# A change to a kernel

A Trainium2 kernel in raw Bass. Each change is traced through the code before it is run; then its result is given, and at the end why.

## The inputs

From the reference program:

~~~python
kernel_name = 'mk_hybrid_d1_jaxref_r4_4eb8dd'
~~~

The reference program's inputs, by name, type and shape:

~~~text
L0_attn_a_x: float32 [4, 1024, 256]
L0_attn_a_Wq: float32 [256, 256]
L0_attn_a_Wk: float32 [256, 256]
L0_attn_a_Wv: float32 [256, 256]
L0_attn_a_Wo: float32 [256, 256]
L0_attn_b_w_qkv: float32 [768, 256]
L0_attn_b_w_fc: float32 [256, 256]
L0_attn_b_b_fc: float32 [256]
L0_attn_b_gamma: float32 [256]
L0_attn_b_beta: float32 [256]
L0_ffn_norm_scale: float32 [256]
L0_ffn_gate_w: float32 [256, 8]
L0_ffn_gate_b: float32 [8]
L0_ffn_mlp1_w: float32 [8, 256, 1024]
L0_ffn_mlp1_b: float32 [8, 1024]
L0_ffn_mlp2_w: float32 [8, 512, 256]
L0_ffn_mlp2_b: float32 [8, 256]
~~~

## The kernel

This version passes the check below. Parts that the changes do not touch are left out, as marked.

~~~python
from contextlib import ExitStack
import concourse.bass as bass
from concourse import mybir
F32 = mybir.dt.float32
BF16 = mybir.dt.bfloat16
I32 = mybir.dt.int32
ALU = mybir.AluOpType
ACT = mybir.ActivationFunctionType
AX = mybir.AxisListType
P = 128
B, S, D = 4, 1024, 256
T = B * S
NT = T // P
KD = D // P
EPS = 1e-5
H, DK = 16, 16
HG = 4
U = B * H // HG
QB = S // P
PAD = 32
NEG = -1e30
Q_PART = (0, 0, 0, 1, 1, 2)
K_PART = (0, 1, 2, 0, 1, 0)
Q_RUNS = ((0, 0, 3), (3, 1, 2), (5, 2, 1))
ROWS = len(Q_PART) * DK
MROWS = 3
E, I = 8, 512
KI = I // P
LIMIT, ALPHA = 7.0, 1.702
MT = 2 * T // P + E
SLOTS = MT * P
def paired(eng, count, body, lead=1):
    pairs = count // 2
    for i in range(lead):
        for s in range(2):
            body(2 * i + s, s, i == 0, i == pairs - 1)
    if pairs > lead + 1:
        with eng.Fori(lead, pairs - 1, 1) as i:
            for s in range(2):
                body(2 * i + s, s, False, False)
    for s in range(2):
        body(count - 2 + s, s, False, True)
# ... lines 43 to 50 left out
class Mem:
    def __init__(self, nc, ctx, tag="", spent=None, whole=None):
        self.nc, self.ctx, self.tag, self.spent, self.whole = nc, ctx, tag, spent, whole
    def sb(self, name, shape, dt=F32):
        return self.ctx.enter_context(self.nc.sbuf_tensor(self.tag + name, shape, dt))
    def ps(self, name, shape, dt=F32):
        return self.ctx.enter_context(self.nc.psum_tensor(self.tag + name, shape, dt))
    def sem(self, name):
        s = self.ctx.enter_context(self.nc.semaphore(self.tag + name))
        if self.spent is not None:
            assert s.num not in [t.num for t in self.spent], "a spent semaphore is used again"
            self.spent.append(s)
        return s
    def pool_dma_sem(self, name):
        return self.whole.enter_context(self.nc.semaphore(self.tag + name))
def project_qkv(nc, mem, g, x_dram, qk_dram, v_dram):
# ... lines 67 to 73 left out
    part = mem.sb("part", [P, 2, 3, 512], BF16)
# ... lines 75 to 80 left out
    w_in = mem.sem("w_in")
    x_in = [mem.sem(f"x_in{s}") for s in range(2)]
    stats_done, mv_done, std_done, rstd_done = (mem.sem(s) for s in ("stats_d", "mv_d", "std_d", "rstd_d"))
# ... lines 84 to 89 left out
    with nc.Block() as block:
# ... lines 91 to 129 left out
        def _(pool):
            pool.memset(vpad[:, :, :, :, DK:PAD], 0.0).then_inc(pad_done, 1)
            pool.wait_ge(pad_done, 1)
            pool.memset(vpad[:, :, :, :, DK:DK + 1], 1.0).then_inc(pad_done, 1)
            def step(c, s, first, last):
                for m in range(4):
                    slot = m % 2
                    pool.wait_ge(mid_done, 4 * c + m + 1)
                    pool.tensor_tensor(part[:, slot, 2], rest[:, slot], part[:, slot, 1],
                                       ALU.subtract).then_inc(lo_done, 1)
            paired(pool, CH, step)
        @block.scalar
        def _(act):
            def root(c, s):
                act.wait_ge(mv_done, c + 1)
                act.activation(std[:, s, :], mv[:, s, :, 1], ACT.Sqrt, bias=g["eps"][:, :]).then_inc(std_done, 1)
            root(0, 0)
            def step(c, s, first, last):
                act.wait_ge(t_done, c + 1)
                act.copy(nT[:, s, 1, :], p_t[:, 1, :]).then_inc(nT1_done, 1)
                for m in range(4):
# ... lines 151 to 154 left out
                    act.copy(part[:, slot, 0], p_qk[:, slot, :]).then_inc(hi_done, 1)
                    act.wait_ge(rest_done, 4 * c + m + 1)
                    act.copy(part[:, slot, 1], rest[:, slot]).then_inc(mid_done, 1)
# ... lines 158 to 167 left out
        def _(dve):
            def statistics(c, s):
                for t in range(4):
                    last = dve.bn_stats(stats[:, t, :], tile_of(g["X"], c * 4 + t))
# ... lines 172 to 176 left out
            def inverse(c, s):
                dve.wait_ge(std_done, c + 1)
# ... lines 179 to 182 left out
                    last = dve.tensor_scalar(n[:, s, t, :], tile_of(g["X"], c * 4 + t), mv[:, s, t, 0:1],
                                             rstd[:, s, t:t + 1], ALU.subtract, ALU.mult)
# ... lines 185 to 191 left out
            def step(c, s, first, last):
# ... lines 193 to 199 left out
                for m in range(4):
# ... lines 201 to 206 left out
                    dve.tensor_tensor(rest[:, slot], p_qk[:, slot, :], part[:, slot, 0],
                                      ALU.subtract).then_inc(rest_done, 1)
# ... lines 209 to 223 left out
        def _(pe):
            pe.wait_ge(w_in, 48)
# ... lines 226 to 253 left out
def sn_items():
# ... lines 255 to 267 left out
                items.append(([(h, qb, 512, w, j * w) for j, h in enumerate(hs)], hs, w, qb + 4))
            else:
                for h in hs:
                    items.append(([(h, qb, 512, w, 0)], (h,), w, qb + 4))
# ... lines 272 to 278 stand in the diff
    steps = [(kb, h) for kb in range(4) for h in range(HG)] + [(kb, h) for kb in range(4, QB) for h in (0, 2)]
    NS = len(steps)
    ends = [max(i for i, st in enumerate(steps) if st[0] == kb) + 1 for kb in range(QB)]
    LOADS = 16 * 2 * len(Q_RUNS)
    Kst = mem.sb("Kst", [P, 3, HG, S], BF16)
# ... lines 284 to 294 left out
    p_mT = p_sn[0:MROWS * HG * QB, MT_ITEM % 2, :].bitcast(BF16)[:, 4 * P:5 * P]
    kq_in, v_in, m_in, ones_done = (mem.sem(s) for s in ("kq_in", "v_in", "m_in", "ones_d"))
    sn_done, sn_read, mx_step, mp_done = (mem.sem(s) for s in ("sn_d", "sn_r", "mx_step", "mp_d"))
    mr_done, mT_done = (mem.sem(s) for s in ("mr_d", "mT_d"))
# ... lines 299 to 304 stand in the diff
        @block.sync
        def _(sp):
            def load(u, s):
                for c, r, n in Q_RUNS:
                    k_part = qk_dram[1, bass.ds(u, 1), 0:n * DK, :, :].rearrange("u p h t -> p (u h t)")
                    q_part = qk_dram[0, bass.ds(u, 1), r * DK:(r + 1) * DK, :, :].rearrange("u d h t -> u d (h t)")
                    sp.dma_start(Kst[c * DK:(c + n) * DK, s, :, :].rearrange("p h t -> p (h t)"), k_part
# ... lines 312 to 314 left out
            def load_v(u, s):
                sp.dma_start(Vst[:, s], v_dram[bass.ds(u, 1), :, :].rearrange("u (k p) d -> p (u k) d", p=P)
# ... lines 317 to 329 left out
            def step(u, s):
                if not (isinstance(u, int) and u >= U - 2):
                    if is_first(u):
                        sp.wait_ge(kq_in, LOADS * 2)
                    else:
                        sp.wait_ge(st_done, NS * u)
                    sp.nop(nofuse=True)
# ... lines 337 to 339 left out
                    sp.nop(nofuse=True)
                    sp.wait_ge(v_in, 16 * (u + 2))
                    sp.nop(nofuse=True)
# ... lines 343 to 352 stand in the diff
                    diag = Pt[:, kb % 2, :, kb * P:(kb + 1) * P]
                    pool.nop(nofuse=True)
                    pool.affine_select(out=diag, in_=diag, compare_op=ALU.is_ge, fill=0.0, base=0,
                                       pattern=[[0, HG], [1, P]], channel_multiplier=-1).then_inc(mask_done, 1)
# ... lines 357 to 362 stand in the diff
                    act.wait_ge(o_out[c], 16 * u)
                act.copy(OT[:, c, :], p_o[:, c, :]).then_inc(o_copied[c], 1)
            def store(u, c):
                act.wait_ge(o_copied[c], u + 1)
                act.dma_start(o_dram[bass.ds(u, 1), :, c * 512:(c + 1) * 512].rearrange("u p t -> (u p) t"),
                              OT[:, c, :]).then_inc(o_out[c], 16)
            def step(u, s, first, last):
                for i, (kb, h) in enumerate(steps):
                    act.wait_ge(st_done, NS * u + i + 1)
# ... lines 372 to 395 left out
        def _(dve):
# ... lines 397 to 399 left out
            def maxima(u, s):
                for k, (_, hs, w, place) in enumerate(items):
                    dve.wait_ge(sn_done, NI * u + k + 1)
                    dve.tensor_reduce(mx[:, hs[0]:hs[-1] + 1, place],
                                      p_sn[:, k % 2, 0:w * len(hs)].rearrange("p (h w) -> p h w", w=w),
                                      AX.X, ALU.max).then_inc(sn_read, 1)
# ... lines 406 to 410 left out
                dve.tensor_scalar(mpart[:, 0], mx[:, :, 0:8], -1.0, None, ALU.mult).then_inc(mx_step, 1)
                dve.wait_ge(mx_step, 4 * u + 2)
                dve.scalar_tensor_tensor(out=mrest[:, :, :], in0=mx[:, :, 0:8], scalar=-1.0, in1=mpart[:, 0],
                                         op0=ALU.mult, op1=ALU.subtract).then_inc(mx_step, 1)
                dve.wait_ge(mx_step, 4 * u + 3)
# ... lines 416 to 421 stand in the diff
        def _(pe):
            def scores_by_query(u, s, k):
                segments, hs, w, place = items[k]
# ... lines 425 to 445 left out
            def scores_by_key(u, s, i):
# ... lines 447 to 457 left out
                mm.then_inc(st_done, 1)
# ... lines 459 to 474 left out
            for i, (kb, h) in enumerate(steps):
                work.append(("scores", i, None, (QB - kb) * (1 if kb < 4 else 2)))
                if i + 1 == ends[0]:
                    work += [("values", QB - 1, c, HG * 1) for c in range(1, 2)]
# ... lines 479 to 489 stand in the diff
                left = U - 1 - u if isinstance(u, int) else U
                count = NI if left >= 2 else NI - AHEAD if left == 1 else 0
                for kind, i, c, cost in work:
# ... lines 493 to 499 left out
                    while done < min(count, NI * spent // total):
# ... lines 501 to 511 left out
def tile_of(t, j):
    return t[:, bass.ds(j, 1), :].rearrange("p a d -> p (a d)")
def project_out(nc, mem, g, o_dram):
    W = HG * P
# ... lines 516 to 520 left out
    p_r = mem.ps("p_r", [P, 2, W])
    p_t = mem.ps("p_t", [P, 2, 512])
    p_x = mem.ps("p_x", [P, 2, 512])
    w_in = mem.sem("w_in")
    o_in = [mem.sem(f"o_in{s}") for s in range(2)]
    rows_done, rec_done, on_done, onT_done, t_done, px_done, x_done, st_done = (
        mem.sem(s) for s in ("rows_d", "rec_d", "on_d", "onT_d", "t_d", "px_d", "x_d", "st_d"))
    with nc.Block() as block:
        @block.sync
        def _(sp):
            sp.dma_start(wo[:, :, :], g["WoT"].rearrange("(k p) n -> p k n", p=P)).then_inc(w_in, 16)
            def step(j, s, first, last):
                if not first:
# ... lines 534 to 548 stand in the diff
                                   start=(k == 0), stop=(k == KD - 1))
                mm.then_inc(px_done, 1)
            def step(j, s, first, last):
                pe.wait_ge(o_in[s], 8 * (j - s) + 16)
                if not first:
                    pe.wait_ge(on_done, j - 1)
                for u in range(HG):
# ... lines 556 to 564 stand in the diff
                act.wait_ge(t_done, j + 1)
                act.copy(OnT[:, s, :], p_t[:, s, 0:D]).then_inc(onT_done, 1)
            paired(act, NT, step)
        @block.vector
        def _(dve):
            def add(j, s):
                dve.wait_ge(px_done, j + 1)
# ... lines 572 to 593 stand in the diff
            for j in range(NT):
                dve.bn_aggr(g["mv"][:, j, :], g["st6"][:, j, :])
def route(nc, mem, g, xs_dram):
# ... lines 597 to 601 left out
    inv = mem.sb("inv", [P, 2, NT])
    srep = mem.sb("srep", [P, D])
    gw = mem.sb("gw", [P, KD, E])
# ... lines 605 to 619 left out
    c_in, chain, roots, n_done, t_done, added, tp_done, tT_done, l_done = (
        mem.sem(s) for s in ("c_in", "chain", "roots", "n_d", "t_d", "added", "tp_d", "tT_d", "l_d"))
    diff_done, exp_done, picks_done, counts_done, slots_done = (
        mem.sem(s) for s in ("diff_d", "exp_d", "picks_d", "cnt_d", "slots_d"))
    kept = mem.sem("kept")
    scattered = mem.pool_dma_sem("scattered")
    with nc.Block() as block:
        @block.sync
        def _(sp):
            sp.dma_start(srep[:, :], g["scale"].partition_broadcast(P)).then_inc(c_in, 16)
            sp.dma_start(gb[:, :], g["gate_b"].partition_broadcast(P)).then_inc(c_in, 16)
            sp.dma_start(gw[:, :, :], g["gate_w"].rearrange("(k p) e -> p k e", p=P)).then_inc(c_in, 16)
        @block.scalar
        def _(act):
            for r in range(2):
                act.wait_ge(chain, 1 if r == 0 else 4)
                act.activation(root[:, r, :], var1[:, :], ACT.Sqrt, bias=g["eps"][:, :]).then_inc(roots, 1)
            def step(j, s, first, last):
                act.wait_ge(tp_done, j + 1)
                act.copy(tT[:, s, :], p_t[:, s, 0:D]).then_inc(tT_done, 1)
                act.wait_ge(t_done, j + 1)
                act.copy(tile_of(g["R"], j), t[:, s, :]).then_inc(kept, 1)
            paired(act, NT, step)
            act.wait_ge(diff_done, 1)
            act.activation(diff[:, 1, :], diff[:, 0, :], ACT.Exp).then_inc(exp_done, 1)
        @block.vector
        def _(dve):
            count = [0]
            def link(ins):
                count[0] += 1
                ins.then_inc(chain, 1)
                dve.wait_ge(chain, count[0])
# ... lines 652 to 658 left out
            dve.wait_ge(c_in, 48)
            def step(j, s, first, last):
# ... lines 661 to 664 left out
                dve.tensor_scalar(n[:, s, :], tile_of(g["X"], j), g["mv"][:, bass.ds(j, 1), 0],
                                  inv[:, 0, bass.ds(j, 1)], ALU.subtract, ALU.mult).then_inc(n_done, 1)
                dve.wait_ge(n_done, j + 1)
                dve.scalar_tensor_tensor(out=t[:, s, :], in0=n[:, s, :], scalar=inv[:, 1, bass.ds(j, 1)],
                                         in1=srep[:, :], op0=ALU.mult, op1=ALU.mult).then_inc(t_done, 1)
# ... lines 670 to 684 left out
            dve.tensor_tensor(diff[:, 0, :], best[:, 1, :], best[:, 0, :], ALU.subtract).then_inc(diff_done, 1)
            dve.tensor_tensor(picks[:, :, :], oh[0][:, :, :].rearrange("p i e -> p e i"),
                              oh[1][:, :, :].rearrange("p i e -> p e i"), ALU.add).then_inc(picks_done, 1)
# ... lines 688 to 717 left out
        def _(pe):
            pe.wait_ge(c_in, 48)
# ... lines 720 to 742 left out
        def _(pool):
            def step(j, s, first, last):
                pool.wait_ge(t_done, j + 1)
                x = tile_of(g["X"], j)
                pool.tensor_tensor(x, x, n[:, s, :], ALU.add).then_inc(added, 1)
            paired(pool, NT, step)
            pool.wait_ge(slots_done, 2)
            pool.wait_ge(kept, NT)
            for i in range(NT):
                for r in range(2):
                    pool.indirect_dma_start(out=xs_dram, out_offset=bass.IndirectOffsetOnAxis(
                        ap=g["slot"][:, r, i:i + 1], axis=0), in_=g["R"][:, i, :], in_offset=None
                    ).then_inc(scattered, 16)
            pool.wait_ge(scattered, 32 * NT)
def experts(nc, mem, g, xs_dram, ys_dram):
# ... lines 758 to 770 left out
    xs_in = [mem.sem(f"xs_in{s}") for s in range(2)]
    y_out = [mem.sem(f"y_out{s}") for s in range(2)]
    tp_done, tT_done, g_done, l_done, glu_done, sig_done, lin_done, prod_done, hid_done, hp_done, hT_done, py_done, y_done = (
        mem.sem(s) for s in ("tp_d", "tT_d", "g_d", "l_d", "glu_d", "sig_d", "lin_d", "prod_d", "hid_d", "hp_d",
                             "hT_d", "py_d", "y_d"))
    with nc.Block() as block:
        @block.sync
        def _(sp):
            def store(j, s):
                sp.wait_ge(y_done, j + 1)
                sp.dma_start(ys_dram[bass.ds(j * P, P), :], y[:, s, :]).then_inc(y_out[s], 16)
            def step(j, s, first, last):
                if not (isinstance(j, int) and j < 2):
                    sp.wait_ge(tp_done, j - 1)
                sp.dma_start(xs[:, s, :], xs_dram[bass.ds(j * P, P), :]).then_inc(xs_in[s], 16)
                if not (isinstance(j, int) and j < 4):
                    store(j - 4, s)
            paired(sp, MT, step, 2)
            for t in range(MT - 4, MT):
                store(t, t % 2)
            for s in range(2):
# ... lines 792 to 798 stand in the diff
                    pe.wait_ge(tT_done, j)
                for k in range(KD):
                    mm = pe.transpose(p_t[:, k * P:(k + 1) * P], xs[:, s, k * P:(k + 1) * P], g["ident"][:, :])
                mm.then_inc(tp_done, 1)
            def up(j, s, e, half, bank, done, read, first):
                if not first:
                    pe.wait_ge(read, j - 1)
                cols = slice(half * I, (half + 1) * I)
                for k in range(KD):
                    pe.matmul(bank[:, s, :], tT[:, s, k * P:(k + 1) * P],
                              g["w1"][:, bass.ds(e, 1), k, cols].rearrange("p a n -> p (a n)"), start=(k == 0), stop=False)
                pe.matmul(bank[:, s, :], g["pick_e"][:, bass.ds(e, 1), :].rearrange("p a n -> p (a n)"),
                          g["b1"][:, cols], start=False, stop=True).then_inc(done, 1)
# ... lines 812 to 818 left out
            def down(j, s, first):
# ... lines 820 to 826 left out
                pe.matmul(p_y[:, 0:D], g["pick_e"][:, bass.ds(e, 1), :].rearrange("p a n -> p (a n)"),
                          g["b2"][:, :], start=False, stop=True).then_inc(py_done, 1)
# ... lines 829 to 873 left out
        def _(dve):
            def step(j, s, first, last):
                dve.wait_ge(g_done, j + 1)
                dve.tensor_scalar(glu[:, s, :], p_g[:, s, :], LIMIT, None, ALU.min).then_inc(glu_done, 1)
                dve.wait_ge(l_done, j + 1)
                dve.tensor_scalar(lin[:, s, :], p_l[:, s, :], LIMIT, -LIMIT, ALU.min, ALU.max).then_inc(lin_done, 1)
                dve.wait_ge(lin_done, j + 1)
                dve.scalar_tensor_tensor(out=lin[:, s, :], in0=lin[:, s, :], scalar=1.0, in1=glu[:, s, :],
                                         op0=ALU.add, op1=ALU.mult).then_inc(prod_done, 1)
                dve.wait_ge(prod_done, j + 1)
                dve.wait_ge(sig_done, j + 1)
                if not first:
                    dve.wait_ge(hp_done, j - 1)
                dve.tensor_tensor(hid[:, s, :], lin[:, s, :], sig[:, s, :], ALU.mult).then_inc(hid_done, 1)
            paired(dve, MT, step)
def combine(nc, mem, g, ys_dram, out=None):
    RING = 4
    got = mem.sb("got", [P, RING, 2, D])
    st6 = mem.sb("st6", [P, 2, 6])
    y_in = [mem.pool_dma_sem(f"y_in{r}") for r in range(RING)]
    half_done, x_done, st_done, stored = (mem.sem(s) for s in ("half_d", "x_d", "st_d", "stored"))
    with nc.Block() as block:
        @block.gpsimd
        def _(pool):
            for i in range(NT):
                if i >= RING:
                    pool.wait_ge(x_done, i - RING + 1)
                for r in range(2):
                    pool.indirect_dma_start(out=got[:, i % RING, r, :], out_offset=None, in_=ys_dram,
                                            in_offset=bass.IndirectOffsetOnAxis(ap=g["slot"][:, r, i:i + 1], axis=0)
                                            ).then_inc(y_in[i % RING], 16)
        @block.vector
        def _(dve):
            for i in range(NT):
                x = g["X"][:, i, :]
                dve.wait_ge(y_in[i % RING], 32 * (i // RING + 1))
                dve.scalar_tensor_tensor(out=x, in0=got[:, i % RING, 0, :], scalar=g["w"][:, 0, i:i + 1], in1=x,
                                         op0=ALU.mult, op1=ALU.add).then_inc(half_done, 1)
                dve.wait_ge(half_done, i + 1)
                dve.scalar_tensor_tensor(out=x, in0=got[:, i % RING, 1, :], scalar=g["w"][:, 1, i:i + 1], in1=x,
                                         op0=ALU.mult, op1=ALU.add).then_inc(x_done, 1)
                if out is None:
                    dve.wait_ge(x_done, i + 1)
                    dve.bn_stats(st6[:, i % 2, :], x).then_inc(st_done, 1)
                    dve.wait_ge(st_done, i + 1)
                    dve.bn_aggr(g["mv"][:, i, :], st6[:, i % 2, :])
        if out is not None:
            @block.sync
            def _(sp):
                for c in range(NT // 4):
                    sp.wait_ge(x_done, 4 * c + 4)
                    sp.dma_start(out[c * 512:(c + 1) * 512, :].rearrange("(t p) d -> p t d", p=P),
                                 g["X"][:, 4 * c:4 * c + 4, :]).then_inc(stored, 16)
                sp.wait_ge(stored, 16 * (NT // 4))
def attend_b(nc, mem, g, spent):
    SCALE = D ** -0.5
    before = list(spent)
# ... lines 931 to 935 left out
    inv = mem.sb("inv", [P, NT])
# ... lines 937 to 949 left out
    c_in, ww_done, ww_read, std_done, inv_done, n_done, nb_done, all_done = (
        mem.sem(s) for s in ("c_in", "ww_d", "ww_r", "std_d", "inv_d", "n_d", "nb_d", "all_d"))
# ... lines 952 to 954 left out
    s_done, m_done, nm_done, e_done, r_done, t_done, h_done, st_done = (
        mem.sem(s) for s in ("s_d", "m_d", "nm_d", "e_d", "r_d", "t_d", "h_d", "st_d"))
# ... lines 957 to 962 left out
    with nc.Block() as block:
        @block.sync
        def _(sp):
            w = g["w_qkv"].rearrange("(m k p) d -> k p m d", m=3, p=P)
            for k in range(KD):
                sp.dma_start(wn[k], w[k]).then_inc(c_in, 16)
                sp.dma_start(wfT[:, k, 0:D], g["w_fcT"][k * P:(k + 1) * P, :]).then_inc(c_in, 16)
            sp.dma_start(bias[:, :], g["b_fc"].partition_broadcast(P)).then_inc(c_in, 16)
            for s in before:
                sp.sem_clear(s)
        @block.gpsimd
        def _(pool):
            pool.wait_ge(c_in, 80)
            def body(b, first):
                pool.wait_ge(n_done, b + 1)
                pool.wait_ge(w_done, IT * b + 4)
                for t in range(QB):
                    last = pool.tensor_tensor(n[:, t, :], n[:, t, :], bias[:, :], ALU.add)
                last.then_inc(nb_done, 1)
            batches(pool, body)
        @block.scalar
        def _(act):
            act.activation(std[:, :], g["mv"][:, :, 1], ACT.Sqrt, bias=g["eps"][:, :]).then_inc(std_done, 1)
            def body(b, first):
                for i in range(0, IT, 2):
                    act.wait_ge(w_done, IT * b + i + 1)
                    act.copy(target(i), p_w[:, 0, :]).then_inc(w_read[0], 1)
                for q in range(QB):
                    s = q % 2
                    if not (first and q < 2):
                        act.wait_ge(t_done, QB * b + q - 1)
                    act.wait_ge(nm_done, QB * b + q + 1)
                    scores = p_s[:, s].rearrange("p a b -> p (a b)")
                    act.activation(scores, scores, ACT.Exp, scale=SCALE, bias=small[:, s, 1:2],
                                   accum_out=small[:, s, 2:3]).then_inc(e_done, 1)
            batches(act, body)
        @block.vector
        def _(dve):
            dve.wait_ge(std_done, 1)
            dve.reciprocal(inv[:, :], std[:, :]).then_inc(inv_done, 1)
# ... lines 1003 to 1006 left out
            dve.wait_ge(inv_done, 1)
            def body(b, first):
# ... lines 1009 to 1012 left out
                    last = dve.tensor_scalar(n[:, t, :], tile_of(g["X"], j), g["mv"][:, bass.ds(j, 1), 0],
                                             inv[:, bass.ds(j, 1)], ALU.subtract, ALU.mult)
# ... lines 1015 to 1020 left out
                dve.tensor_reduce(nsum[:, :], nT[:, :, :], AX.X, ALU.add).then_inc(ns_done, 1)
                dve.wait_ge(ns_done, b + 1)
                dve.tensor_copy(nsum_rep[:, :, :], nsum[:, :].unsqueeze(2).to_broadcast([P, KD, P])).then_inc(rep_done, 1)
                def maximum(q):
# ... lines 1025 to 1028 left out
                    dve.tensor_scalar(small[:, s, 1:2], small[:, s, 0:1], -SCALE, None, ALU.mult).then_inc(nm_done, 1)
                def result(q):
# ... lines 1031 to 1035 left out
                    dve.tensor_tensor(small[:, s, 4:5], small[:, s, 2:3], small[:, s, 3:4], ALU.mult).then_inc(t_done, 1)
                    dve.wait_ge(t_done, j + 1)
                    dve.scalar_tensor_tensor(out=tile_of(g["R"], j), in0=vsum[:, :], scalar=small[:, s, 4:5],
                                             in1=n[:, q, :], op0=ALU.mult, op1=ALU.add).then_inc(h_done, 1)
                def statistics(q):
                    dve.bn_stats(tile_of(g["st6"], b * QB + q), tile_of(g["R"], b * QB + q)).then_inc(st_done, 1)
# ... lines 1042 to 1063 left out
            dve.wait_ge(st_done, (QB - 1) * B)
# ... lines 1065 to 1067 left out
        def _(pe):
            pe.wait_ge(c_in, 80)
# ... lines 1070 to 1079 left out
            def body(b, first):
# ... lines 1081 to 1100 left out
                for q in range(QB):
                    if not (first and q < 2):
                        pe.wait_ge(e_done, QB * b + q - 1)
                    for half in range(2):
                        for k in range(KD):
                            mm = pe.matmul(p_s[:, q % 2, half, :], gT[:, k, q * P:(q + 1) * P],
                                           nT[:, k, half * 512:(half + 1) * 512], start=(k == 0), stop=(k == KD - 1))
                    mm.then_inc(s_done, 1)
                    if q == 0:
# ... lines 1110 to 1112 left out
                        for k in range(KD):
                            mm = pe.matmul(p_v[:, 0:D], nsum_rep[:, k, :], Nw[:, k, :], start=(k == 0), stop=(k == KD - 1))
                        mm.then_inc(pv_done, 1)
            batches(pe, body)
def add_b(nc, mem, g):
    a = mem.sb("a", [P, 2, D])
    std = mem.sb("std", [P, NT])
# ... lines 1120 to 1127 stand in the diff
            sp.dma_start(gam[:, :], g["gamma"].partition_broadcast(P)).then_inc(c_in, 16)
            sp.dma_start(bet[:, :], g["beta"].partition_broadcast(P)).then_inc(c_in, 16)
        @block.scalar
        def _(act):
            act.activation(std[:, :], g["mv2"][:, :, 1], ACT.Sqrt, bias=g["eps"][:, :]).then_inc(std_done, 1)
        @block.gpsimd
        def _(pool):
            pool.wait_ge(c_in, 32)
# ... lines 1136 to 1159 stand in the diff
                    finish(j - 1, 1 - s)
            paired(dve, NT, step)
            finish(NT - 1, 1)
            dve.wait_ge(x_done, NT)
            for j in range(NT - 2, NT):
                last = dve.bn_stats(g["st6"][:, j, :], g["X"][:, j, :])
            last.then_inc(st_done, 1)
# ... lines 1167 to 1173 stand in the diff
    g["before"] = mem.sb("before", [P, P], BF16)
    g["onesb"] = mem.sb("onesb", [P, P], BF16)
    g["ones"] = mem.sb("ones", [P, E * NT])
    g["eps"] = mem.sb("eps", [P, 1])
    g["rev"] = mem.sb("rev", [P, E])
    g["tile_starts"] = mem.sb("tile_starts", [P, NT])
    g["tile_no"] = mem.sb("tile_no", [P, MT])
    set_done, = (mem.sem(s) for s in ("set_d",))
    g["zeroed"] = mem.sem("zeroed")
    zeros = g["R"]
    with nc.Block() as block:
        @block.gpsimd
        def _(pool):
            pool.memset(zeros[:, 0:8, :], 0.0).then_inc(set_done, 1)
            for name, value in (("ident", 0.0), ("identb", 0.0), ("maskb", 0.0), ("before", 1.0), ("onesb", 1.0),
                                ("ones", 1.0), ("eps", EPS)):
                pool.memset(g[name][:, :], value).then_inc(set_done, 1)
            pool.wait_ge(set_done, 8)
            for name in ("ident", "identb"):
                pool.affine_select(out=g[name][:, :], in_=g[name][:, :], compare_op=ALU.not_equal, fill=1.0, base=0,
                                   pattern=[[-1, P]], channel_multiplier=1)
            pool.affine_select(out=g["maskb"][:, :], in_=g["maskb"][:, :], compare_op=ALU.is_ge, fill=NEG, base=0,
                               pattern=[[-1, P]], channel_multiplier=1)
            pool.affine_select(out=g["before"][:, :], in_=g["before"][:, :], compare_op=ALU.is_gt, fill=0.0, base=0,
                               pattern=[[1, P]], channel_multiplier=-1)
# ... lines 1199 to 1275 stand in the diff
    v_dram = nc.dram_tensor("v_padded", [U, S, HG * PAD], F32).ap()
    o_dram = nc.dram_tensor("o_rows", [U, P, S], F32).ap()
    xs_dram = nc.dram_tensor("slot_rows", [SLOTS, D], F32).ap()
    ys_dram = nc.dram_tensor("slot_results", [SLOTS, D], F32).ap()
    with ExitStack() as whole:
        keep = Mem(nc, whole)
        g["X"] = keep.sb("X", [P, NT, D])
        g["R"] = keep.sb("R", [P, NT, D])
        g["st6"] = keep.sb("st6", [P, NT, 6])
        g["mv"] = keep.sb("mv_all", [P, NT, 2])
        g["mv2"] = keep.sb("mv2_all", [P, NT, 2])
# ... lines 1287 to 1301 stand in the diff
        phase(route, "r1_", xs_dram)
        phase(experts, "e1_", xs_dram, ys_dram)
        if stop == 2:
            return phase(combine, "c1_", ys_dram, out=out)
        phase(combine, "c1_", ys_dram)
        phase(attend_b, "b_", spent)
        phase(add_b, "ab_")
        if stop == 3:
            return save(nc, keep, g, out)
        phase(route, "r2_", xs_dram)
        phase(experts, "e2_", xs_dram, ys_dram)
        phase(combine, "c2_", ys_dram, out=out)
def save(nc, mem, g, out):
    stored = mem.sem("dbg_stored")
    with nc.Block() as block:
        @block.sync
        def _(sp):
            sp.dma_start(out.rearrange("(t p) d -> p t d", p=P), g["X"][:, :, :]).then_inc(stored, 16)
            sp.wait_ge(stored, 16)
def laid_out(inputs):
# ... lines 1322 to 1327 left out
    b1 = v["ffn_mlp1_b"]
# ... lines 1329 to 1349 left out
~~~

## The check

Each version is built for the chip and then run in the instruction-level simulator with its race detector on. The run must end, and the outputs must be finite and agree with the reference within bounds. A version can fail by a data race, a semaphore race, a deadlock, NaN or inf, wrong values, a read of memory that it has not written, or a refusal by the build. The simulator fills memory that was never written with NaN and refuses most reads of bytes that still belong to an earlier tile.

## Change 1, to the kernel above

~~~diff
--- before.py
+++ after.py
@@ -272,7 +272,55 @@
     narrow = next(i for i, it in enumerate(items) if i > 2 and len(it[0]) * it[2] <= 2 * P)
     items.insert(MT_ITEM, items.pop(narrow))
     return items
-def attend_a(nc, mem, g, qk_dram, v_dram, o_dram):
+def expert_biases(mem, g):
+    W = 2 * I + D
+    raw = mem.sb("raw", [P, W])
+    hi = mem.sb("hi", [P, W], BF16)
+    mid = mem.sb("mid", [P, W], BF16)
+    part = mem.sb("part", [P, 3])
+    zero, b_in, sel, chain = (mem.sem(s) for s in ("zero", "b_in", "sel", "chain"))
+    def clear(dve):
+        dve.memset(raw[:, :], 0.0).then_inc(zero, 1)
+    def load_biases(act):
+        act.wait_ge(zero, 1)
+        for m in range(3):
+            act.dma_start(raw[m * E:(m + 1) * E, 0:2 * I], g["mlp1_b"]).then_inc(b_in, 16)
+            act.dma_start(raw[m * E:(m + 1) * E, 2 * I:W], g["mlp2_b"]).then_inc(b_in, 16)
+    def select_experts(pool):
+        pool.memset(part[:, :], 1.0).then_inc(sel, 1)
+        pool.memset(g["pick_e"][:, :, :], 0.0).then_inc(sel, 1)
+        pool.wait_ge(sel, 2)
+        pool.affine_select(out=part[:, :], in_=part[:, :], compare_op=ALU.is_ge, fill=0.0, base=0,
+                           pattern=[[-E, 3]], channel_multiplier=1).then_inc(sel, 1)
+        pool.wait_ge(sel, 3)
+        pool.affine_select(out=part[:, :], in_=part[:, :], compare_op=ALU.is_ge, fill=0.0, base=E - 1,
+                           pattern=[[E, 3]], channel_multiplier=-1).then_inc(sel, 1)
+        for m in range(3):
+            pool.affine_select(out=g["pick_e"][:, :, :], in_=g["pick_e"][:, :, :], compare_op=ALU.not_equal,
+                               fill=1.0, base=-m * E, pattern=[[-1, E], [0, P]], channel_multiplier=1
+                               ).then_inc(sel, 1)
+            pool.wait_ge(sel, 5 + m)
+    def split(dve):
+        count = [0]
+        def link(ins):
+            count[0] += 1
+            ins.then_inc(chain, 1)
+            dve.wait_ge(chain, count[0])
+        dve.wait_ge(b_in, 96)
+        dve.wait_ge(sel, 4)
+        link(dve.tensor_copy(hi[:, :], raw[:, :]))
+        link(dve.tensor_tensor(raw[:, :], raw[:, :], hi[:, :], ALU.subtract))
+        link(dve.tensor_copy(mid[:, :], raw[:, :]))
+        link(dve.tensor_tensor(raw[:, :], raw[:, :], mid[:, :], ALU.subtract))
+        link(dve.tensor_scalar(raw[:, :], raw[:, :], part[:, 2:3], None, ALU.mult))
+        link(dve.scalar_tensor_tensor(out=raw[:, :], in0=mid[:, :], scalar=part[:, 1:2], in1=raw[:, :],
+                                      op0=ALU.mult, op1=ALU.add))
+        link(dve.scalar_tensor_tensor(out=raw[:, :], in0=hi[:, :], scalar=part[:, 0:1], in1=raw[:, :],
+                                      op0=ALU.mult, op1=ALU.add))
+        link(dve.tensor_copy(g["b1"][:, :], raw[:, 0:2 * I]))
+        link(dve.tensor_copy(g["b2"][:, :], raw[:, 2 * I:W]))
+    return clear, load_biases, select_experts, split
+def attend_a(nc, mem, g, qk_dram, v_dram, o_dram, xs_dram):
     items = sn_items()
     NI = len(items)
     AHEAD = 14
@@ -299,6 +347,7 @@
     st_done, exp_done, mask_done, pv_done = (mem.sem(s) for s in ("st_d", "exp_d", "mask_d", "pv_d"))
     o_copied = [mem.sem(f"o_c{c}") for c in range(2)]
     o_out = [mem.sem(f"o_out{c}") for c in range(2)]
+    clear, load_biases, select_experts, split = expert_biases(mem, g)
     def is_first(u):
         return isinstance(u, int) and u == 0
     with nc.Block() as block:
@@ -343,10 +392,15 @@
                     load_v(u + 2, (s + 2) % 3)
                 if not (isinstance(u, int) and u == U - 1):
                     max_rows(u + 1, (s + 1) % 3)
+                if isinstance(u, int) and u < 2:
+                    for i in range(u, MT // 8, 2):
+                        sp.dma_start(xs_dram[i * 8 * P:(i + 1) * 8 * P, :].rearrange("(p t) d -> p t d", p=P),
+                                     g["R"][:, 0:8, :]).then_inc(g["zeroed"], 16)
             rotating(sp, step)
+            sp.wait_ge(g["zeroed"], 16 * (MT // 8))
         @block.gpsimd
         def _(pool):
-            pool.memset(Kst[ROWS:P, :, :, :], 1.0).then_inc(ones_done, 1)
+            select_experts(pool)
             def step(u, s, first, last):
                 for kb in range(QB):
                     pool.wait_ge(exp_done, NS * u + ends[kb])
@@ -357,6 +411,7 @@
             paired(pool, U, step)
         @block.scalar
         def _(act):
+            load_biases(act)
             def copy_out(u, c):
                 act.wait_ge(pv_done, QB * u + (4 if c == 0 else QB))
                 if not (isinstance(u, int) and u == 0):
@@ -416,6 +471,9 @@
                 dve.tensor_copy(mpart[:, 1], mrest[:, :, :]).then_inc(mx_step, 1)
                 dve.wait_ge(mx_step, 4 * u + 4)
                 dve.tensor_tensor(mpart[:, 2], mrest[:, :, :], mpart[:, 1], ALU.subtract).then_inc(mp_done, 1)
+            clear(dve)
+            dve.memset(Kst[ROWS:P, :, :, :], 1.0).then_inc(ones_done, 1)
+            split(dve)
             rotating(dve, maxima)
             maxima_row(U - 1)
         @block.tensor
@@ -479,11 +537,11 @@
                 elif i + 1 in ends:
                     work += [("values", kb - 1, c, HG * (4 - max(kb - 1 - 4 * c, 0))) for c in range((kb - 1) // 4, 2)]
             total = sum(w[-1] for w in work)
-            pe.wait_ge(ones_done, 1)
             for k in range(NI):
                 scores_by_query(0, 0, k)
             for k in range(AHEAD):
                 scores_by_query(1, 1, k)
+            pe.wait_ge(ones_done, 1)
             def step(u, s):
                 pe.wait_ge(m_in, 48 * (u + 1))
                 done = spent = 0
@@ -534,15 +592,24 @@
                     sp.wait_ge(rows_done, j - 1)
                 src = o_dram[bass.ds((j // QB) * HG, HG), :, bass.ds((j % QB) * P, P)]
                 sp.dma_start(Ot[:, s], src.rearrange("u p t -> p u t")).then_inc(o_in[s], 16)
+                if s == 1:
+                    e, k = j // (NT // E), (j // 2) % 2
+                    sp.dma_start(g["w1"][:, bass.ds(e, 1), bass.ds(k, 1), :].rearrange("p e k n -> p (e k n)"),
+                                 g["mlp1"][bass.ds(e, 1), bass.ds(k * P, P), :].rearrange("e p n -> p (e n)")
+                                 ).then_inc(g["w_in"], 16)
+                    sp.dma_start(g["w2"][:, bass.ds(e, 1), bass.ds(2 * k, 2), :].rearrange("p e k n -> p (e k) n"),
+                                 g["mlp2"][bass.ds(e, 1), bass.ds(2 * k * P, 2 * P), :]
+                                 .rearrange("e (k p) n -> p (e k) n", p=P)).then_inc(g["w_in"], 16)
             paired(sp, NT, step)
         @block.tensor
         def _(pe):
             pe.wait_ge(w_in, 16)
-            def finish(j, s, first):
+            def turn(j, s):
                 pe.wait_ge(on_done, j + 1)
                 for k in range(KD):
                     mm = pe.transpose(p_t[:, s, k * P:(k + 1) * P], On[:, s, k * P:(k + 1) * P], g["ident"][:, :])
                 mm.then_inc(t_done, 1)
+            def multiply(j, s):
                 pe.wait_ge(onT_done, j + 1)
                 for k in range(KD):
                     mm = pe.matmul(p_x[:, s, 0:D], OnT[:, s, k * P:(k + 1) * P], wo[:, k, :],
@@ -556,9 +623,14 @@
                     mm = pe.transpose(p_r[:, s, u * P:(u + 1) * P], Ot[:, s, u, :], g["ident"][:, :])
                 mm.then_inc(rows_done, 1)
                 if not (first and s == 0):
-                    finish(j - 1, 1 - s, first)
+                    turn(j - 1, 1 - s)
+                if not first:
+                    multiply(j - 2, s)
             paired(pe, NT, step)
-            finish(NT - 1, 1, False)
+            turn(NT - 1, 1)
+            for t in range(NT - 2, NT):
+                pe.wait_ge(x_done, t - 1)
+                multiply(t, t % 2)
         @block.scalar
         def _(act):
             def step(j, s, first, last):
@@ -572,22 +644,23 @@
                 x = tile_of(g["X"], j)
                 dve.tensor_tensor(x, p_x[:, s, 0:D], x, ALU.add).then_inc(x_done, 1)
             def step(j, s, first, last):
-                if not first:
-                    dve.wait_ge(x_done, j - 1)
                 dve.wait_ge(rows_done, j + 1)
                 rows = p_r[:, s, :].rearrange("p (h c) -> p h c", c=PAD)
                 dve.reciprocal(rec[:, s, :], rows[:, :, DK]).then_inc(rec_done, 1)
-                if not first:
-                    dve.bn_stats(tile_of(g["st6"], j - 2), tile_of(g["X"], j - 2))
                 dve.wait_ge(rec_done, j + 1)
                 dve.tensor_tensor(On[:, s, :].rearrange("p (h d) -> p h d", d=DK), rows[:, :, 0:DK],
                                   rec[:, s, :].unsqueeze(2).to_broadcast([P, H, DK]), ALU.mult).then_inc(on_done, 1)
-                if not (first and s == 0):
-                    add(j - 1, 1 - s)
-            paired(dve, NT, step)
+                if not (isinstance(j, int) and j < 3):
+                    dve.wait_ge(x_done, j - 2)
+                    dve.nop(nofuse=True)
+                    dve.bn_stats(tile_of(g["st6"], j - 3), tile_of(g["X"], j - 3))
+                if not first:
+                    add(j - 2, s)
+            paired(dve, NT, step, 2)
+            add(NT - 2, 0)
             add(NT - 1, 1)
             dve.wait_ge(x_done, NT)
-            for j in range(NT - 2, NT):
+            for j in range(NT - 3, NT):
                 last = dve.bn_stats(g["st6"][:, j, :], g["X"][:, j, :])
             last.then_inc(st_done, 1)
             dve.wait_ge(st_done, 1)
@@ -792,7 +865,7 @@
                 sp.wait_ge(y_out[s], 16 * MT // 2)
         @block.tensor
         def _(pe):
-            pe.wait_ge(g["w_in"], 2 * 16 * E)
+            pe.wait_ge(g["w_in"], 2 * 16 * NT // 2)
             def rows(j, s, first):
                 pe.wait_ge(xs_in[s], 8 * (j - s) + 16)
                 if not first:
@@ -1120,8 +1193,8 @@
     inv = mem.sb("inv", [P, NT])
     gam = mem.sb("gam", [P, D])
     bet = mem.sb("bet", [P, D])
-    c_in, std_done, inv_done, a_done, scaled, shifted, x_done, st_done = (
-        mem.sem(s) for s in ("c_in", "std_d", "inv_d", "a_d", "scaled", "shifted", "x_d", "st_d"))
+    c_in, std_done, inv_done, a_done, shifted, x_done, st_done = (
+        mem.sem(s) for s in ("c_in", "std_d", "inv_d", "a_d", "shifted", "x_d", "st_d"))
     with nc.Block() as block:
         @block.sync
         def _(sp):
@@ -1136,24 +1209,24 @@
             def step(j, s, first, last):
                 x = tile_of(g["X"], j)
                 pool.tensor_tensor(x, x, bet[:, :], ALU.add).then_inc(shifted, 1)
-                pool.wait_ge(a_done, j + 1)
-                pool.tensor_tensor(a[:, s, :], a[:, s, :], gam[:, :], ALU.mult).then_inc(scaled, 1)
             paired(pool, NT, step)
         @block.vector
         def _(dve):
             dve.wait_ge(std_done, 1)
             dve.reciprocal(inv[:, :], std[:, :]).then_inc(inv_done, 1)
             dve.wait_ge(inv_done, 1)
+            dve.wait_ge(c_in, 32)
             def finish(j, s):
                 x = tile_of(g["X"], j)
-                dve.wait_ge(scaled, j + 1)
+                dve.wait_ge(a_done, j + 1)
                 dve.wait_ge(shifted, j + 1)
-                dve.tensor_tensor(x, x, a[:, s, :], ALU.add).then_inc(x_done, 1)
+                dve.scalar_tensor_tensor(out=x, in0=a[:, s, :], scalar=inv[:, bass.ds(j, 1)], in1=x,
+                                         op0=ALU.mult, op1=ALU.add).then_inc(x_done, 1)
             def step(j, s, first, last):
                 if not first:
                     dve.wait_ge(x_done, j - 1)
-                dve.tensor_scalar(a[:, s, :], tile_of(g["R"], j), g["mv2"][:, bass.ds(j, 1), 0], inv[:, bass.ds(j, 1)],
-                                  ALU.subtract, ALU.mult).then_inc(a_done, 1)
+                dve.scalar_tensor_tensor(out=a[:, s, :], in0=tile_of(g["R"], j), scalar=g["mv2"][:, bass.ds(j, 1), 0],
+                                         in1=gam[:, :], op0=ALU.subtract, op1=ALU.mult).then_inc(a_done, 1)
                 if not first:
                     dve.bn_stats(tile_of(g["st6"], j - 2), tile_of(g["X"], j - 2))
                 if not (first and s == 0):
@@ -1167,7 +1240,7 @@
             dve.wait_ge(st_done, 1)
             for j in range(NT):
                 dve.bn_aggr(g["mv"][:, j, :], g["st6"][:, j, :])
-def constants(nc, mem, g, xs_dram):
+def constants(nc, mem, g):
     g["ident"] = mem.sb("ident", [P, P])
     g["identb"] = mem.sb("identb", [P, P], BF16)
     g["maskb"] = mem.sb("maskb", [P, P], BF16)
@@ -1199,77 +1272,6 @@
             for name, base, step, count in (("rev", E, -1, E), ("tile_starts", 0, P, NT), ("tile_no", 0, 1, MT)):
                 pool.iota(g[name][:, :], pattern=[[step, count]], base=base, channel_multiplier=0,
                           allow_small_or_imprecise_dtypes=True)
-        @block.sync
-        def _(sp):
-            sp.wait_ge(set_done, 1)
-            for i in range(MT // 8):
-                sp.dma_start(xs_dram[i * 8 * P:(i + 1) * 8 * P, :].rearrange("(p t) d -> p t d", p=P), zeros[:, 0:8, :]
-                             ).then_inc(g["zeroed"], 16)
-            sp.wait_ge(g["zeroed"], 16 * (MT // 8))
-def expert_weights(nc, mem, g):
-    g["w1"] = mem.sb("w1", [P, E, KD, 2 * I])
-    g["w2"] = mem.sb("w2", [P, E, KI, D])
-    g["b1"] = mem.sb("b1", [P, 2 * I], BF16)
-    g["b2"] = mem.sb("b2", [P, D], BF16)
-    g["pick_e"] = mem.sb("pick_e", [P, E, P], BF16)
-    g["w_in"] = mem.sem("w_in")
-def split_biases(nc, mem, g):
-    W = 2 * I + D
-    raw = mem.sb("raw", [P, W])
-    hi = mem.sb("hi", [P, W], BF16)
-    mid = mem.sb("mid", [P, W], BF16)
-    r = mem.sb("r", [P, W])
-    out = mem.sb("out", [P, W])
-    part = mem.sb("part", [P, 3])
-    zero, b_in, sel, chain = (mem.sem(s) for s in ("zero", "b_in", "sel", "chain"))
-    with nc.Block() as block:
-        @block.sync
-        def _(sp):
-            for e in range(E):
-                sp.dma_start(g["w1"][:, e], g["mlp1"][e].rearrange("(k p) n -> p k n", p=P)).then_inc(g["w_in"], 16)
-                sp.dma_start(g["w2"][:, e], g["mlp2"][e].rearrange("(k p) n -> p k n", p=P)).then_inc(g["w_in"], 16)
-        @block.scalar
-        def _(act):
-            act.wait_ge(zero, 1)
-            for m in range(3):
-                act.dma_start(raw[m * E:(m + 1) * E, 0:2 * I], g["mlp1_b"]).then_inc(b_in, 16)
-                act.dma_start(raw[m * E:(m + 1) * E, 2 * I:W], g["mlp2_b"]).then_inc(b_in, 16)
-        @block.gpsimd
-        def _(pool):
-            pool.memset(raw[:, :], 0.0).then_inc(zero, 1)
-            pool.memset(part[:, :], 1.0).then_inc(sel, 1)
-            pool.memset(g["pick_e"][:, :, :], 0.0).then_inc(sel, 1)
-            pool.wait_ge(sel, 2)
-            pool.affine_select(out=part[:, :], in_=part[:, :], compare_op=ALU.is_ge, fill=0.0, base=0,
-                               pattern=[[-E, 3]], channel_multiplier=1).then_inc(sel, 1)
-            pool.wait_ge(sel, 3)
-            pool.affine_select(out=part[:, :], in_=part[:, :], compare_op=ALU.is_ge, fill=0.0, base=E - 1,
-                               pattern=[[E, 3]], channel_multiplier=-1).then_inc(sel, 1)
-            for m in range(3):
-                pool.affine_select(out=g["pick_e"][:, :, :], in_=g["pick_e"][:, :, :], compare_op=ALU.not_equal,
-                                   fill=1.0, base=-m * E, pattern=[[-1, E], [0, P]], channel_multiplier=1
-                                   ).then_inc(sel, 1)
-                pool.wait_ge(sel, 5 + m)
-        @block.vector
-        def _(dve):
-            count = [0]
-            def link(ins):
-                count[0] += 1
-                ins.then_inc(chain, 1)
-                dve.wait_ge(chain, count[0])
-            dve.wait_ge(b_in, 96)
-            dve.wait_ge(sel, 4)
-            link(dve.tensor_copy(hi[:, :], raw[:, :]))
-            link(dve.tensor_tensor(r[:, :], raw[:, :], hi[:, :], ALU.subtract))
-            link(dve.tensor_copy(mid[:, :], r[:, :]))
-            link(dve.tensor_tensor(r[:, :], r[:, :], mid[:, :], ALU.subtract))
-            link(dve.tensor_scalar(out[:, :], hi[:, :], part[:, 0:1], None, ALU.mult))
-            link(dve.scalar_tensor_tensor(out=out[:, :], in0=mid[:, :], scalar=part[:, 1:2], in1=out[:, :],
-                                          op0=ALU.mult, op1=ALU.add))
-            link(dve.scalar_tensor_tensor(out=out[:, :], in0=r[:, :], scalar=part[:, 2:3], in1=out[:, :],
-                                          op0=ALU.mult, op1=ALU.add))
-            link(dve.tensor_copy(g["b1"][:, :], out[:, 0:2 * I]))
-            link(dve.tensor_copy(g["b2"][:, :], out[:, 2 * I:W]))
 def program(nc, a, out, stop=99):
     g = dict(a)
     qk_dram = nc.dram_tensor("qk_parts", [2, U, 3 * DK, HG, S], BF16).ap()
@@ -1287,15 +1289,19 @@
         g["w"] = keep.sb("w", [P, 2, NT])
         g["slot"] = keep.sb("slot", [P, 2, NT], I32)
         g["expert"] = keep.sb("expert", [P, MT], I32)
-        constants(nc, keep, g, xs_dram)
+        g["b1"] = keep.sb("b1", [P, 2 * I], BF16)
+        g["b2"] = keep.sb("b2", [P, D], BF16)
+        g["pick_e"] = keep.sb("pick_e", [P, E, P], BF16)
+        g["w_in"] = keep.sem("w_in")
+        constants(nc, keep, g)
         spent = []
         def phase(f, tag, *args, **kw):
             with ExitStack() as own:
                 f(nc, Mem(nc, own, tag, spent, whole), g, *args, **kw)
         phase(project_qkv, "a1_", a["x"], qk_dram, v_dram)
-        phase(attend_a, "a2_", qk_dram, v_dram, o_dram)
-        expert_weights(nc, keep, g)
-        phase(split_biases, "sb_")
+        phase(attend_a, "a2_", qk_dram, v_dram, o_dram, xs_dram)
+        g["w1"] = keep.sb("w1", [P, E, KD, 2 * I])
+        g["w2"] = keep.sb("w2", [P, E, KI, D])
         phase(project_out, "a3_", o_dram)
         if stop == 1:
             return save(nc, keep, g, out)
~~~

### Trace

1. Hunks in order.
- `expert_biases`: the old `split_biases` body as four closures; tiles raw, hi, mid, part; semaphores zero, b_in, sel, chain; r and out dropped.
- `attend_a`: takes `xs_dram` and calls the closures; zero-fill DMAs from R on sync; the Kst memset goes from pool to vector; `ones_done` wait moves later on tensor.
- `project_out`: w1/w2 loads in the sync loop; `finish` splits into `turn` and `multiply`; vector runs `add` two tiles behind and bn_stats three behind, lead 2.
- `experts`: w_in threshold 256 becomes 512.
- `add_b`: pool scaling folded into two vector instructions; `scaled` removed.
- `constants`: sync block removed; old bias functions removed.
- `program`: b1, b2, pick_e, w_in allocated early; w1, w2 after attend_a.

2. Do the bias closures hang? Vector runs `clear(dve)` first, so zero=1 and scalar issues six DMAs: 6*16=96, the value of `dve.wait_ge(b_in, 96)`. Pool's sel counts: two memsets 2, part selects 3 and 4, pick_e selects 5, 6, 7. Pool waits only for itself. Vector's sel>=4 could only be reached early if pick_e's first select finished before part's second; the two are consecutive on one engine. The Trainium skill calls GpSimd's queue strict FIFO per Q7, and completion needs all eight cores, so the fourth increment is part's. No cycle.

3. Are the bias values the same? Each link waits its own chain count. raw becomes raw-hi, then raw-mid, then times part[:,2]; mid*part[:,1] and hi*part[:,0] are added. Input and output cover identical elements wherever they alias. Rows 0..7 keep hi, 8..15 mid, 16..23 the remainder; all other rows get zero from part. At most one term per row is nonzero, so the new order of adding changes nothing. raw is fully written by the memset and DMAs before any read. All operands lie in SBUF, and each pointer scalar starts on partition 0.

4. Kst rows 96..127 are now set by vector, after clear and before split. K loads end at row 96 (Q_RUNS' furthest c+n is 6, times 16), so they are disjoint. The `ones_done` wait comes after the two prologue loops of `scores_by_query`. Could those read rows 96 and up? Their body is left out. Those rows pair with the maxima rows that `max_rows` loads, and these derive from this very pass, so the first pass cannot depend on them; the printed `pe.wait_ge(m_in, ...)` also comes only in step. The prologue waits for maxima, which vector reaches after split; split needs only scalar DMAs and pool, neither waiting on tensor at that point. No cycle appears.

5. Zero fill. MT = 2*4096/128+8 = 72, so MT//8 = 9. u=0 issues i=0,2,4,6,8 and u=1 issues 1,3,5,7: nine DMAs, 144 increments, equal to `16 * (MT // 8)`. This needs `rotating` to pass 0 and 1 as Python ints; its body is left out. Printed uses show int 0 and ints U-2 and U-1 in step; with 16 bodies and three slots, two peeled at each end leave 12 = 4*3, which fits, but one at the front and three at the end would also fit. If u=1 sat in the loop the last wait would hang; the printed lines do not establish that.
The source R[:,0:8] is cleared in constants. No printed line of project_qkv or attend_a writes R; the left-out lines cannot be checked. The final wait precedes route's scatter and its writes to R.

6. w1/w2 loads run for odd j. j=1: e=0,k=0; j=3: e=0,k=1; j=17: e=4,k=0; j=31: e=7,k=1. w1 takes 128 rows at k*128 per load; w2 takes chunks 2k,2k+1 from rows 2k*128 for 256 rows. Every block is covered once. Sixteen odd j times 32 gives 512 = `2 * 16 * NT // 2`. Shapes: [128,1024] both sides, then [128,2,256] both sides. Dynamic bounds stay inside: e<=7, 2k+2<=4, 256+256<=512. Both tiles are allocated before the phase.

7. `project_out` tensor side. j=0 rows; j=1 rows, turn(0); j=2 rows, turn(1), multiply(0); j=17 turn(16), multiply(15); j=31 turn(30), multiply(29); tail turn(31), multiply(30), multiply(31). p_t[s] in turn(j-1) was last copied for j-3; multiply(j-3) in the previous step waited onT_done j-2, which closes it. OnT: scalar overwrites for j after t_done j+1, and turn(j) follows multiply(j-2) on tensor, whose matmuls complete in program order.

8. p_x[s]: does multiply(j-2) overwrite before `add(j-4)` has read it? Vector runs add(j-4) in its step j-2; On for j-1 comes later and raises on_done to j, which turn(j-1) waits for just before. Vector is strict FIFO by the skill, though the skill warns that a following read may still see stale data. That warning concerns reads of a fresh write; here an earlier read must finish. The held-back PSUM read precedes a reciprocal whose rec_done vector itself waits on, then On. At the tail, add(29) follows the last On, and `pe.wait_ge(x_done, t - 1)` gives 30 for t=31, exactly add(29). Closed there. Each slot of p_x is 2 KiB, its own bank.

9. Vector side: does lead 2 line up? j=0,1 skip add; j=2 add(0); j=3 waits x_done 1, bn_stats(0), add(1). In the middle, j=16 waits 14, bn_stats(13), add(14). j=31 bn_stats(28), add(29). Tail adds 30 and 31, waits 32, bn_stats 29..31: all 32 covered. The int test j<3 is right because ints 0..3 are peeled. On[s] is reused after rows_done j+1, which follows turn(j-2). rec[s] is reused after the same signal, since tensor waited on_done j-1. Cycle check: add(j-2) needs multiply(j-2), which needs on_done j from vector's preceding step. None.

10. `add_b`: (R-mean)*gam, then *inv + x equals the former scaling. Vector now waits c_in 32 before reading gam. finish waits a_done and shifted. a[s] is rewritten after x_done j-1, that is after finish(j-2). Pool touches each X tile only once, before shifted. No wait on `scaled` remains in the printed lines.

11. Names and space: b1, b2, pick_e enter g before attend_a. The new attend_a tiles add about 10 KiB; the total cannot be formed. The four semaphores move phase, leaving the spent total unchanged before attend_b.

12. No printed line fails. The riskiest new access is multiply(31) into p_x[1], closed by the explicit x_done wait at 30; the main uncertainty is `rotating`'s peeling for the zero-fill count. The forecast is that the version passes.

Verdict before the run: it passes the check (chance of passing: 79 in 100).

### Result

The version passed the check.

## Why change 1 passed

A near version failed with a data race:

~~~text
PsumBankConflict: PSUM bank conflict (core 0): PE WRITE(a3_p_x) and the earlier DVE READ(a3_p_x) both use PSUM bank 5, partitions 0-31, and nothing orders them: the earlier instruction is DVE instruction #1022 and engine PE is only synchronized with DVE instructions through #1020.
Prior Instruction I-5965 : DVE TensorTensor wait:S[a3_px_d]>=30 out=[dt.float32@X_set+7424:[[8192, 128], [1, 256]]] in=[dt.float32@a3_p_x_set+512:[[1024, 128], [1, 256]], dt.float32@X_set+7424:[[8192, 128], [1, 256]]] op=AluOpType.add  update:S[a3_x_d]++1
[cut]
~~~

From that version to this one:

~~~diff
--- before.py
+++ after.py
@@ -630,4 +630,5 @@
             turn(NT - 1, 1)
             for t in range(NT - 2, NT):
+                pe.wait_ge(x_done, t - 1)
                 multiply(t, t % 2)
         @block.scalar
~~~

The break is p_x slot reuse in `project_out`. Splitting `finish` and moving `add` from one tile behind to two lets vector read a slot after issuing the `On` that releases tensor.

In the loop, `multiply(j - 2, s)` follows `turn(j - 1, 1 - s)`, which waits for on_done j. The increment comes from On(j-1) in vector step j-1, behind add(j-4) in step j-2, so the old slot has been read.

The tail has no such cover. In step 31 vector runs On(31), bn_stats(28), add(29). `turn(NT - 1, 1)` waits only for on_done 32, and `multiply(31, 1)` rewrites the slot that add(29) reads. `pe.wait_ge(x_done, t - 1)` supplies the order: 30 for t=31, reached exactly when add(29) finishes.

The near version lacks this line. Its message names add(29): `a3_px_d]>=30`, X offset 7424 = 29*256, p_x offset 512, which is slot 1. Tensor is ordered only through #1020, two instructions before #1022, which fits On(31) then bn_stats(28) if the printed `nop` between them is not counted.

The deciding rule is the message's: a PE write and a DVE read of one bank and partitions must be ordered. The PSUM page states the same for the chip, per bank and quadrant.

The trace in hindsight. The forecast was right. Step 8 decided it: it found that add(29) follows the last On and that the tail wait of 30 for t=31 closes the slot. The pass settles, for the simulator, step 5's doubt over the left-out `rotating` body, step 4's reading of the left-out score loop, and step 11's unformed space total. Those three steps rested on left-out lines. Whether R stays zero the pass does not show: `combine` gathers only the slots that `route` scatters into, so other finite filler values would not reach the output.

To carry over. When a consumer is delayed by one more stage, check again whether the signal that releases its producer still follows the last read of the reused PSUM slot, and do it separately for the loop and for the drained tail.
